# A change to a kernel

A Trainium2 kernel in raw Bass. Each change is traced through the code before it is run; then its result is given, and at the end why.

## The inputs

From the reference program:

~~~python
kernel_name = 'mk_adaln_d1_jaxref_r8_f7d8bc'
~~~

The reference program's inputs, by name, type and shape:

~~~text
L0_attn_x: float32 [16, 512, 128]
L0_attn_Win: float32 [128, 256]
L0_attn_bin_: float32 [256]
L0_attn_Bp: float32 [256, 16]
L0_attn_Cp: float32 [16, 256]
L0_attn_Dp: float32 [256]
L0_attn_Wout: float32 [256, 128]
L0_attn_bout: float32 [128]
L0_ffn_Wr: float32 [128, 8]
L0_ffn_br: float32 [8]
L0_ffn_W1: float32 [8, 128, 512]
L0_ffn_b1: float32 [8, 512]
L0_ffn_g1: float32 [8, 512]
L0_ffn_be1: float32 [8, 512]
L0_ffn_W2: float32 [8, 512, 128]
L0_ffn_b2: float32 [8, 128]
L0_ffn_g2: float32 [8, 128]
L0_ffn_be2: float32 [8, 128]
L0_c: float32 [16, 128]
L0_wmod: float32 [128, 768]
~~~

## The kernel

This version passes the check below. Parts that the changes do not touch are left out, as marked.

~~~python
from contextlib import ExitStack
import concourse.bass as bass
from concourse import mybir
def adaln_ssm_moe_kernel(nc, x_in, win_in, bin_in, bp_in, cp_in, dp_in, wout_in, bout_in, wr_in, br_in,
                         w1_in, b1_in, g1_in, be1_in, w2_in, b2_in, g2_in, be2_in, c_in, wmod_in, out):
    F32, F32R, BF16 = mybir.dt.float32, mybir.dt.float32r, mybir.dt.bfloat16
    I32, U32 = mybir.dt.int32, mybir.dt.uint32
    ALU = mybir.AluOpType
    ACT = mybir.ActivationFunctionType
    AX = mybir.AxisListType.X
    B, L, D = x_in.shape
    P = 128
    J = L // P
    T = B * L
    NT = T // P
    DI, NS = bp_in.shape
    CI = DI // P
    E, _, F = w1_in.shape
    CF = F // P
    TOPK = 2
    EPS = 1e-5
    DECAY = 0.9
    REGION = T + P
# ... lines 24 to 30 stand in the diff
    ROUND1 = (ROUND1_BATCHES * J * TOPK * P - E * (P - 1)) // P
    ROUND2 = EXPERT_TILES - ROUND1
    assert ROUND1 % 8 == 0 and GROUP_ENDS[-1] == B and max(ROUND1, ROUND2) <= P
    assert D == P and B % 8 == 0 and E * CF == 4 * J * TOPK
    x_v = x_in.rearrange("b l d -> (b l) d").rearrange("(n p) d -> p n d", p=P)
    out_v = out.rearrange("b l d -> (b l) d").rearrange("(n p) d -> p n d", p=P)
    rows_d = nc.dram_tensor("expert_rows", (SPARE + NSPARE * P, ROW), F32, kind="Internal").ap()
    results_d = nc.dram_tensor("expert_results", (TOPK * T, D), F32, kind="Internal").ap()
    results_v = results_d.rearrange("(n p k) d -> p n (k d)", p=P, k=TOPK)
# ... lines 40 to 42 left out
    with ExitStack() as ctx:
        def sb(name, shape, dt=F32):
            return ctx.enter_context(nc.sbuf_tensor(name, shape, dt))
        def sem(name):
            return ctx.enter_context(nc.semaphore(name))
        bank = [ctx.enter_context(nc.psum_tensor(f"bank{n}", [P, 512], F32)) for n in range(8)]
        X = sb("X", [P, NT, D])
        W1hi = sb("W1hi", [P, E, F], F32R)
        W1lo = sb("W1lo", [P, E, F], F32R)
        W2 = sb("W2", [P, E * CF, D])
        SLOTS = 8
        shifts = sb("shifts", [P, SLOTS, 3 * D])
        shifts_flat = shifts[:].rearrange("p n d -> p (n d)")
        gb_rows = sb("gb_rows", [P, B, D])
        win = sb("win", [P, DI])
# ... lines 58 to 64 stand in the diff
        dcol = sb("dcol", [P, CI])
        boutc = sb("boutc", [P, 1])
# ... lines 67 to 72 left out
        RESULTS = 8
# ... lines 74 to 92 left out
        b1hi = sb("b1hi", [E, F], F32R)
        b1_parts = sb("b1_parts", [P, E, F], F32R)
# ... lines 95 to 101 stand in the diff
        eps = sb("eps", [P, 1])
        root_of_eps = sb("root_of_eps", [P, 1])
# ... lines 104 to 107 left out
        token = sb("token", [P, NT])
        padding = sb("padding", [P, ROW])
# ... lines 110 to 126 left out
        nm = [sb(f"nm_{q}", [P, 2 * J]) for q in range(2)]
        ve12, sq12, hv12, rs12, nm12 = [sb(f"{name}_12", [P, 2, J]) for name in ("ve", "sq", "hv", "rs", "nm")]
# ... lines 129 to 135 stand in the diff
        besti = [sb(f"besti_{q}", [P, J, 8], U32) for q in range(2)]
        hot = [sb(f"hot_{q}", [P, J, TOPK, E]) for q in range(2)]
        hots = [sb(f"hots_{q}", [P, J + 1, E], BF16) for q in range(2)]
        region = sb("region", [P, E], BF16)
        placed = [sb(f"placed_{q}", [P, J, TOPK, E]) for q in range(2)]
        slot = [sb(f"slot_{k}", [P, J, TOPK], I32) for k in range(RING)]
        GROUPS = len(GROUP_ENDS)
        EE = GROUPS * E
        cnt = sb("cnt", [P, EE])
        cnt_i = sb("cnt_i", [P, GROUPS, E], I32)
# ... lines 146 to 152 stand in the diff
        W1E = 2
        w1_raw = [shifts_flat[:, q * W1E * F:(q + 1) * W1E * F].rearrange("p (e f) -> p e f", e=W1E) for q in range(2)]
# ... lines 155 to 158 left out
        past = sb("past", [P, EE])
        hop = sb("hop", [P, EE])
        full = sb("full", [P, E + EE])
        own_turn = sb("own_turn", [P, 1])
        spread = sb("spread", [P, 2, P])
        tile_e = sb("tile_e", [P, EXPERT_TILES])
        experts = sb("experts", [P, EXPERT_TILES], I32)
        tile_row = sb("tile_row", [P, EXPERT_TILES], I32)
        hrow = [sb(f"hrow_{n}", [P, ROW])[:] for n in range(SLOTS)]
# ... lines 168 to 179 left out
        VS = 8
        vs = [wmod[:, (2 + n) * D:(3 + n) * D] for n in range(4)] + [sb(f"vs_{n}", [P, D])[:] for n in range(4, VS)]
        second_gains = [t[0:E, :] for t in vs[VS - 2:]]
# ... lines 183 to 189 stand in the diff
        EARLY = EXPERT_TILES // 8 + 1 - EARLY_TURN
        FIRST_COMBINED = 50
        GB_PARTS = 4
# ... lines 193 to 198 stand in the diff
            return FIRST_COMBINED + 2 * (b * J + j)
        def pieces_at(i):
            return [(b, j) for b in range(EARLY) for j in range(J) if piece_tile(b, j) == i]
        assert all(tiles_for(b) + 11 <= piece_tile(b, 0) for b in range(EARLY))
# ... lines 203 to 207 left out
        shift_rows += [of[:, n * 3 * D:(n + 1) * 3 * D] for of in (xi_flat[1], mix_flat) for n in range(2)]
# ... lines 209 to 213 left out
        def pair_uses(i):
            return sum(pair(m) == pair(i) for m in range(min(i // 2 * 2 + 2, EXPERT_TILES)))
# ... lines 216 to 220 left out
        def last_user(i):
            return max((m for m in range(i) if ring(m) == ring(i)), default=None)
# ... lines 223 to 236 left out
        small_loaded = sem("small_loaded")
# ... lines 238 to 249 left out
        (n1_ready, t1_done, h1T_ready, xi0_done, xi1_done, xi0_ready, xi1_ready, z_done,
# ... lines 251 to 260 stand in the diff
        newton = [[sem(f"{what}{n}_ready") for what in ("sq", "hv", "rs")] for n in range(2)]
        cube_ready = sem("cube_ready")
        stats_ready, first_stats_ready, first_mv_ready = sem("stats_ready"), sem("first_stats_ready"), sem("first_mv_ready")
        rows_stored = [sem(f"rows_stored{k}") for k in range(RING)]
        sums_done, sums_copied, sums_stored, sums_loaded, w2_ready = (
            sem("sums_done"), sem("sums_copied"), sem("sums_stored"), sem("sums_loaded"), sem("w2_ready"))
        count_done, counts_ready, table_step, spread_ready, spread_done, table_ready, padding_stored = (
            sem("count_done"), sem("counts_ready"), sem("table_step"), sem("spread_ready"), sem("spread_done"),
            sem("table_ready"), sem("padding_stored"))
        hrow_loaded = [sem(f"hrow_loaded{n}") for n in range(SLOTS)]
        (t3_done, h3hi_ready, h3lo_ready, h_done, r_ready, tr_done, rT_ready, y_done, stf_ready, v0_ready, v_ready, sty_ready,
         vg_ready, vs_ready, y_ready, target_ready) = [sem(n) for n in (
# ... lines 273 to 275 left out
        results_stored = [sem(f"pair_of_results_stored{n}") for n in range(RESULTS)]
# ... lines 277 to 281 left out
        lead_ready, half_gate_ready, gates_ready, last_y_ready = sem("lead_ready"), sem("half_gate_ready"), sem("gates_ready"), sem("last_y_ready")
# ... lines 283 to 287 left out
        def on(i, n):
            return not isinstance(i, int) or 0 <= i < n
# ... lines 290 to 311 left out
        def tiles(b):
            return bass.ds(b * J, J)
        @block.sync
        def _(sp):
# ... lines 316 to 319 left out
            sp.dma_start(win[:], win_in).then_inc(small_loaded, 16)
            sp.dma_start(wout[:], wout_in.rearrange("(c p) d -> p c d", p=P)).then_inc(small_loaded, 16)
            sp.dma_start(bp[:], bp_in.rearrange("(c p) s -> p c s", p=P)).then_inc(small_loaded, 16)
            sp.dma_start(cp[:], cp_in).then_inc(small_loaded, 16)
# ... lines 324 to 330 stand in the diff
            sp.dma_start(be1r[:], be1_in.rearrange("e (c p) -> (e c) p", p=P)).then_inc(gains_loaded, 16)
# ... lines 332 to 357 left out
            sp.dma_start(means[:, 0:E, :], sums_d[1:2].broadcast_to([P, E, D])).then_inc(sums_loaded, 16)
# ... lines 359 to 361 left out
            sp.dma_start(b1_parts[0:1, :, :].bitcast(F32), b1hi[:].bitcast(F32)).then_inc(b1_stored, 16)
            sp.dma_start(b1_parts[1:2, :, :].bitcast(F32), b1lo[:].bitcast(F32)).then_inc(b1_stored, 16)
            sp.wait_ge(dve_setup, SETUP_PADDING)
            for n in range(NSPARE):
                sp.dma_start(rows_d[SPARE + n * P:SPARE + (n + 1) * P, :], padding[:]).then_inc(spare_stored, 16)
# ... lines 367 to 375 left out
            row_of, expert_of = {}, {}
# ... lines 377 to 390 left out
            for k in range(RING):
                sp.wait_ge(rows_stored[k], stored(ROUND1_BATCHES, k))
            def load_rows(i, n):
                sp.dma_start(hrow[n], rows_d[bass.ds(row_of[i], P), :]).then_inc(hrow_loaded[n], 16)
            SHIFT_LAG = SLOTS // 2
            def load_shifts(i):
                if i % AT_ONCE == 0:
# ... lines 398 to 405 stand in the diff
                    load_row_numbers(i)
                sp.wait_ge(t3_done, i + 1 - SLOTS)
                sp.wait_ge(target_ready, i + 1 - SLOTS)
# ... lines 409 to 415 left out
            def store_padding(e):
# ... lines 417 to 422 left out
                sp.dma_start(rows_d[bass.ds(count_of[e] + e * REGION, P), :], padding[:]).then_inc(padding_stored, 16)
# ... lines 424 to 431 left out
            for k in range(RING):
                sp.wait_ge(rows_stored[k], stored(B, k))
            def results_of(tiles_stored):
                for n in range(RESULTS):
                    last = max(i for i in range(tiles_stored) if pair(i) == n)
                    sp.wait_ge(results_stored[n], 16 * pair_uses(last))
            def load_early(b):
# ... lines 439 to 442 left out
                sp.dma_start(early01[b % 2], results_v[:, tiles(b), :]).then_inc(early_loaded[b % 2], 16)
            def store_early(b):
                sp.wait_ge(early_out_ready, (b + 1) * J)
                sp.dma_start(out_v[:, tiles(b), :], X[:, tiles(b), :]).then_inc(out_stored, 16)
# ... lines 447 to 467 left out
            def load_late(b):
                results_of(tiles_for(b))
                sp.dma_start(late01[b], results_v[:, tiles(b), :]).then_inc(late_loaded[b], 16)
# ... lines 471 to 482 left out
            def store_late(b):
                sp.wait_ge(late_out_ready, b - EARLY + 1)
                sp.dma_start(out_v[:, tiles(b), :], X[:, tiles(b), :]).then_inc(out_stored, 16)
# ... lines 486 to 498 left out
        def _(pool):
            nc.gpsimd.iota(offs[:], pattern=[[1, P]], base=0, channel_multiplier=-1).then_inc(pool_consts, 1)
            nc.gpsimd.iota(iota_ei[:], pattern=[[1, E]], base=0, channel_multiplier=0).then_inc(pool_consts, 1)
            nc.gpsimd.iota(token_i[:], pattern=[[TOPK * P, NT]], base=0, channel_multiplier=TOPK).then_inc(pool_consts, 1)
# ... lines 503 to 506 left out
            for n in range(E // W1E):
# ... lines 508 to 514 left out
                for m in range(PIECES):
                    cut = slice(m * width, (m + 1) * width)
                    pool.wait_ge(w1hi_ready, n * PIECES + m + 1)
                    ins = nc.gpsimd.tensor_tensor(W1lo[:, part, cut], w1_raw[n % 2][:, :, cut], W1hi[:, part, cut], ALU.subtract)
                ins.then_inc(w1lo_ready, 1)
            def rows_of(b):
                pool.wait_ge(rows_ready, b + 1)
                pool.wait_ge(ids_ready, b + 1)
                pool.wait_ge(slot_ready, b + 1)
                pool.nop(nofuse=True)
# ... lines 525 to 564 stand in the diff
                    pool.wait_ge(gb_loaded, 16 * GB_PARTS)
# ... lines 566 to 568 left out
                                        ALU.mult).then_inc(early_gb_ready, 1)
            def early_out_of(b, j):
# ... lines 571 to 584 stand in the diff
                for b, j in pieces_at(i - 1):
# ... lines 586 to 594 stand in the diff
                early_gb_of(EARLY - 1, j)
            for j in range(J):
                early_out_of(EARLY - 1, j)
        @block.scalar
        def _(act):
            act.wait_ge(c_loaded, 16)
# ... lines 601 to 607 stand in the diff
                act.wait_ge(dve_setup, SETUP_PADDING)
                nc.scalar.activation(b1hi[:], b1f[:], ACT.Copy).then_inc(act_setup, 1)
                nc.scalar.activation(onesr[:], onesf[:], ACT.Copy).then_inc(act_setup, 1)
# ... lines 611 to 616 left out
            def mixer_step(s, q, e, k):
# ... lines 618 to 622 left out
                if on(s - 2, B):
                    act.wait_ge(t2_done, s - 1)
                    nc.scalar.activation(h2T[q][:], bank[6][:], ACT.Identity, bias=mod[:, 3, bass.ds(s - 2, 1)],
                                         scale=mod[:, 4, bass.ds(s - 2, 1)]).then_inc(h2T_ready, 1)
# ... lines 627 to 641 left out
                if on(s - 2, B):
                    act.wait_ge(back_done, s - 1)
# ... lines 644 to 651 stand in the diff
                                         scale=mod[:, 2, bass.ds(s, 1)]).then_inc(mix_ready, 1)
                if on(s - 1, B):
                    normalise(s - 1, n2[1 - q], 0, rs[q], nm[q], range(J // 2, J)).then_inc(n2_ready, 1)
# ... lines 655 to 676 left out
            def transposed_r(s, q):
                act.wait_ge(tr_done, s)
                nc.scalar.activation(rT[1 - q][:], bank[3 * q][:], ACT.Copy).then_inc(rT_ready, 1)
            def expert_step(s, n):
                q = n % 2
                if on(s + 1, EXPERT_TILES):
                    act.wait_ge(t3_done, s + 2)
                    nc.scalar.activation(h3hi[1 - q][:], bank[7 - q][:, 0:P], ACT.Copy).then_inc(h3hi_ready, 1)
# ... lines 685 to 691 left out
                if on(s - 3, EXPERT_TILES):
                    act.wait_ge(v0_ready, s - 2)
                    if on(s - 5, EXPERT_TILES):
                        act.wait_ge(vg_ready, s - 4)
# ... lines 696 to 706 stand in the diff
                    act.wait_ge(mve_ready, s)
# ... lines 708 to 715 left out
            def write_late(b):
                act.wait_ge(late_total_done, b - EARLY + 1)
                nc.scalar.activation(X[:, tiles(b), :], late_total[b], ACT.Copy).then_inc(late_out_ready, 1)
# ... lines 719 to 727 left out
        def _(dve):
            vec = nc.vector
            done = [0]
            def mark(ins):
                ins.then_inc(dve_setup, 1)
                done[0] += 1
            dve.wait_ge(pool_consts, 5)
            vec.tensor_scalar(ident[:], offs[:], 0.0, None, ALU.is_equal)
# ... lines 736 to 738 left out
            vec.tensor_copy(token[:], token_i[:])
            vec.tensor_scalar(own_tile[:], offs[:, 0:1], -1.0, None, ALU.mult)
            vec.memset(begin_row[:, EE:EE + 1], float(SPARE))
            vec.memset(hots[0][:, J, :], 0.0)
# ... lines 743 to 753 stand in the diff
            assert done[0] == SETUP_CT
            def first_mods():
# ... lines 756 to 760 left out
                mark(vec.tensor_scalar(mod[:, 4, :], m[:, 4, :], 1.0, None, ALU.add))
                assert done[0] == SETUP_MOD
# ... lines 763 to 774 left out
            def gains_setup():
                dve.wait_ge(pe_setup, 4)
                vec.tensor_copy(g1T[:], bank[7][:, 0:E * CF])
                vec.tensor_scalar(be1_g1m[:, :, 1], bank[7][:, 0:E * CF], 1.0 / F, None, ALU.mult)
                mark(vec.tensor_copy(be1_g1m[:, :, 0], bank[7][:, E * CF:2 * E * CF]))
                assert done[0] == SETUP_SUMS
                dve.wait_ge(act_setup, 2)
                mark(vec.tensor_tensor(b1lo[:], b1f[:], b1hi[:], ALU.subtract))
                assert done[0] == SETUP_END
# ... lines 784 to 786 left out
            def table_step_done(ins):
# ... lines 788 to 794 stand in the diff
            def own_sums(parts):
                vec.tensor_reduce(own_e[:], past[:, 0:parts], axis=AX, op=ALU.add)
                table_step_done(vec.tensor_reduce(own_hop[:], hop[:, 0:parts], axis=AX, op=ALU.add))
            def own_first_row():
                table_step_done(vec.scalar_tensor_tensor(own_row[:], own_tile[:], float(P), own_hop[:], ALU.mult, ALU.add))
            def spread_out():
                vec.tensor_scalar(spread[:, 0, :], ident[:], own_e[:], None, ALU.mult)
                ins = vec.tensor_scalar(spread[:, 1, :], ident[:], own_row[:], None, ALU.mult)
# ... lines 803 to 832 left out
            def round2_table(n):
# ... lines 834 to 858 left out
                if n == 8:
                    passed(EE)
                if n == 9:
                    own_sums(EE)
                if n == 10:
                    vec.tensor_reduce(own_turn[:], past[:, E - 1:EE - E:E], axis=AX, op=ALU.add)
                    own_first_row()
                if n == 11:
                    vec.tensor_tensor(own_row[:], own_row[:], begin_row[:, 0:1], ALU.add)
                    table_step_done(vec.scalar_tensor_tensor(own_e[:], own_turn[:], -float(E), own_e[:], ALU.mult, ALU.add))
# ... lines 869 to 875 stand in the diff
            def first_stats(b, j):
# ... lines 877 to 910 left out
            def scale_w2(s, m):
                n = (s - W2_FROM) * W2_PIECES + m
                if 0 <= n < E * CF:
                    if n == 0:
                        dve.wait_ge(sums_loaded, 16)
                    ins = vec.scalar_tensor_tensor(W2[:, n:n + 1, :], W2[:, n:n + 1, :], g1T[:, n:n + 1],
# ... lines 917 to 925 left out
            def mixer_step(s, q, e, k):
# ... lines 927 to 931 left out
                k3 = (k - 3) % RING
# ... lines 933 to 940 left out
                    copy_sums(0)
# ... lines 942 to 949 stand in the diff
                round1_table(s, 0)
                if on(c, B):
                    dve.wait_ge(logit_ready, c + 1)
                    dve.nop(nofuse=True)
                    for j in range(J):
                        ins = vec.max(best[:, c * J + j, :], logit[p][:, j, :])
                    ins.then_inc(best_ready, 1)
                scale_w2(s, 1)
                round1_table(s, 1)
                if on(c, B):
                    dve.wait_ge(best_ready, c + 1)
                    dve.nop(nofuse=True)
                    for j in range(J):
                        ins = vec.max_index(besti[p][:, j, :], best[:, c * J + j, :], logit[p][:, j, :])
# ... lines 964 to 966 left out
                if on(c, B):
                    dve.wait_ge(besti_ready, c + 1)
                    vec.tensor_tensor(
                        hot[p][:], iota_e[:].rearrange("p (a b e) -> p a b e", a=1, b=1).broadcast_to([P, J, TOPK, E]),
                        besti[p][:, :, 0:TOPK].rearrange("p j (k o) -> p j k o", o=1).broadcast_to([P, J, TOPK, E]),
# ... lines 972 to 978 stand in the diff
                    xa = X[:, tiles(a), :]
# ... lines 980 to 986 stand in the diff
                    for j in range(J):
# ... lines 988 to 1029 left out
                if any_norm:
# ... lines 1031 to 1033 left out
                    if on(s - 3, B):
                        dve.wait_ge(n2_ready, s - 2)
# ... lines 1036 to 1043 left out
                if on(c, B):
                    dve.wait_ge(rank_done, c + 1)
                    if c in GROUP_ENDS[:-1]:
                        vec.tensor_copy(cnt_i[:, GROUP_ENDS.index(c), :], bank[7][:, COUNTS])
# ... lines 1048 to 1054 stand in the diff
                    first_mv(s + 3)
                refine(0)
# ... lines 1057 to 1061 left out
                if on(c, B):
                    dve.wait_ge(placed_ready, c + 1)
                    with nc.allow_low_precision(reason="one whole number below 2**24 and zeros"):
                        vec.tensor_reduce(slot[k3][:], placed[p][:], axis=AX, op=ALU.add).then_inc(slot_ready, 1)
# ... lines 1066 to 1077 left out
            dve.wait_ge(small_loaded, 16 * 9)
# ... lines 1079 to 1090 left out
            mark(ins)
            assert done[0] == SETUP_MIX
# ... lines 1093 to 1096 left out
            dve.wait_ge(best_ready, B)
            vec.tensor_tensor(lead[:], best[:, :, 0], best[:, :, 1], ALU.subtract).then_inc(lead_ready, 1)
            dve.wait_ge(table_ready, 1)
            def target_of(i, n):
# ... lines 1101 to 1113 stand in the diff
                k3 = ring(s - 3)
# ... lines 1115 to 1117 left out
                vec.scalar_tensor_tensor(wide(v0[p]), wide(bank[4 + p][:, 0:D]), rse[q][:, 0:1],
                                         wide(shift_rows[k3][:, 0:D]), ALU.mult, ALU.add).then_inc(v0_ready, 1)
            def reciprocals(s, p):
                both = norms(s - 1)
                dve.wait_ge(sde_ready, s - 1)
                if on(s - 7, LAST_SHIFTED):
                    dve.wait_ge(vs_ready, s - 6)
                vec.reciprocal(rse[p][:, both], sde[p][:, both]).then_inc(rse_ready, 1)
            def scaled(s, p):
                vec.scalar_tensor_tensor(wide(vg[p][:]), wide(v[p][:]), mve[p][:, 1, 0:1], wide(shift_rows[ring(s - 5)][:, D:2 * D]),
                                         ALU.subtract, ALU.mult).then_inc(vg_ready, 1)
                if s - 5 >= LAST_SHIFTED:
                    last_y(s - 5, p)
            def value_stats(s, q):
                dve.wait_ge(v_ready, s - 3)
                dve.nop(nofuse=True)
                vec.bn_stats(sty[q][:], v[q][:]).then_inc(sty_ready, 1)
# ... lines 1135 to 1162 left out
            def expert_step(s, n):
# ... lines 1164 to 1167 left out
                if s == TABLE2_STEPS + 1:
                    dve.wait_ge(spread_done, 2)
# ... lines 1170 to 1203 left out
            def early_sum(b, j):
# ... lines 1205 to 1207 left out
                ins = vec.scalar_tensor_tensor(ysum[b % 2][:, j, :], early01[b % 2][:, j, D:2 * D],
                                               gate[:, 1, b * J + j:b * J + j + 1], y0g[b % 2][:, j, :], ALU.mult, ALU.add)
                ins.then_inc(early_sum_ready, 1)
            def late_sum(b, groups):
                for j in groups:
                    dve.wait_ge(early_y0g_ready, b * J + j + 1)
                    ins = vec.scalar_tensor_tensor(late_sums[b][:, j, :], late01[b][:, j, D:2 * D],
# ... lines 1215 to 1229 left out
            for h in range(2):
# ... lines 1231 to 1234 left out
                vec.tensor_tensor(late_sums[LAST][:, part, :], late_sums[LAST][:, part, :],
                                  gb_rows[:, LAST:B, :].broadcast_to([P, HALF, D]), ALU.mult).then_inc(last_gb_ready, 1)
# ... lines 1237 to 1239 left out
        def _(pe):
            mm, tr = nc.tensor.matmul, nc.tensor.transpose
            pe.wait_ge(dve_setup, SETUP_PADDING)
            pe.wait_ge(act_setup, 1)
            tr(bank[0][:, 0:B], c_act[:], ident[0:B, 0:B]).then_inc(pe_setup, 1)
# ... lines 1245 to 1252 left out
            mm(bank[4][0:B, D:2 * D], cT[:], wmod[:, 5 * D:6 * D], start=True, stop=True).then_inc(pe_setup, 1)
            keep_busy(3)
            pe.wait_ge(small_loaded, 16 * 9)
# ... lines 1256 to 1259 left out
            def gains():
                pe.wait_ge(gains_loaded, 48)
                tr(bank[7][:, 0:E * CF], g1r[:], ident[0:E * CF, 0:E * CF])
                tr(bank[7][:, E * CF:2 * E * CF], be1r[:], ident[0:E * CF, 0:E * CF]).then_inc(pe_setup, 1)
# ... lines 1264 to 1274 left out
            def transpose_batch(to, of):
                for j in range(J):
                    ins = tr(bank[to][:, j * P:(j + 1) * P], of(j), ident[:])
                return ins
            def mixer_step(s, q, e, k):
                p = 1 - q
                if on(s, B):
                    pe.wait_ge(h1T_ready, s + 1)
                    mm(bank[1][:], win[:, 0:P], h1T[q][:], start=True, stop=True).then_inc(xi0_done, 1)
                    mm(bank[2][:], win[:, P:2 * P], h1T[q][:], start=True, stop=True).then_inc(xi1_done, 1)
# ... lines 1285 to 1287 left out
                if on(s - 2, B):
                    pe.wait_ge(n2_ready, s - 1)
                    if on(s - 3, B):
# ... lines 1291 to 1304 stand in the diff
                        mm(acc[:, j + 1:J, :], ones[:], hots[p][:, j:j + 1, :].broadcast_to([P, J - 1 - j, E]),
# ... lines 1306 to 1308 left out
                    mm(acc, ones[:], hots[p][:, J:J + 1, :].broadcast_to([P, J, E]),
# ... lines 1310 to 1312 left out
                if on(s, B):
                    pe.wait_ge(xi0_ready, s + 1)
                    mm(bank[3][:], wz[:, 0, :], xi[q][:, 0, :], start=True, stop=False)
                    pe.wait_ge(xi1_ready, s + 1)
                    mm(bank[3][:], wz[:, 1, :], xi[q][:, 1, :], start=False, stop=False)
                    mm(bank[3][:, 1:L], wv[:, 0, :], xi[q][:, 0, 0:L - 1], start=False, stop=False)
                    mm(bank[3][:, 1:L], wv[:, 1, :], xi[q][:, 1, 0:L - 1], start=False, stop=True).then_inc(z_done, 1)
# ... lines 1320 to 1322 left out
                if on(s - 2, B):
                    pe.wait_ge(h2T_ready, s - 1)
# ... lines 1325 to 1333 stand in the diff
                if on(s - SUMS_FROM, E):
# ... lines 1335 to 1337 left out
            pe.wait_ge(x1_ready, B)
            mm(bank[5][:, 0:E], ones[:], hots[B % 2][:, J, :], start=True, stop=True).then_inc(count_done, 1)
            pe.wait_ge(placed_ready, B)
            pe.wait_ge(rows_ready, B)
# ... lines 1342 to 1346 left out
            def load_expert(i):
                _, values = nc.values_load_multi_w_load_instructions(
                    experts[0:1, i:i + 1], engines=(mybir.EngineType.PE,), min_val=0, max_val=E - 1,
                    skip_runtime_bounds_check_because="a count of experts, cut off at E - 1")
                expert_of[i] = values[0]
            def expert_step(s, n):
                q, p = n % 2, 1 - n % 2
# ... lines 1354 to 1360 stand in the diff
                    pe.wait_ge(h3lo_ready, s + 1)
                    if on(s - 2, EXPERT_TILES):
                        pe.wait_ge(r_ready, s - 1)
                    mm(h, onesr[:], b1_parts[:, bass.ds(e, 1), :], start=True, stop=False)
                    mm(h, h3hi[q][:], W1hi[:, bass.ds(e, 1), :], start=False, stop=False)
                    mm(h, h3hi[q][:], W1lo[:, bass.ds(e, 1), :], start=False, stop=False)
                    mm(h, h3lo[q][:], W1hi[:, bass.ds(e, 1), :], start=False, stop=True).then_inc(h_done, 1)
                if on(s + 1, EXPERT_TILES):
                    load_expert(s + 1)
                if on(s - 1, EXPERT_TILES):
                    pe.wait_ge(r_ready, s)
                    for ch in range(CF):
                        ins = tr(bank[3 * q][:, ch * P:(ch + 1) * P], r[p][:, ch * P:(ch + 1) * P], ident[:])
                    ins.then_inc(tr_done, 1)
                if on(s - 2, EXPERT_TILES):
                    e2 = expert_of[s - 2]
                    acc = bank[4 + q][:, 0:D].rearrange("p (o d) -> p o d", o=1)
                    pe.wait_ge(rT_ready, s - 1)
                    if on(s - 4, EXPERT_TILES):
# ... lines 1380 to 1386 stand in the diff
                    ins.then_inc(y_done, 1)
# ... lines 1388 to 1392 left out
            for b in range(EARLY, LAST):
                mm(late_total[b], ident[:], X[:, tiles(b), :], start=True, stop=False)
            for b in range(EARLY, LAST):
                pe.wait_ge(late_gb_ready, b - EARLY + 1)
                mm(late_total[b], ident[:], late_sums[b], start=False, stop=True).then_inc(late_total_done, 1)
# ... lines 1398 to 1416 left out
~~~

## The check

Each version is built for the chip and then run in the instruction-level simulator with its race detector on. The run must end, and the outputs must be finite and agree with the reference within bounds. A version can fail by a data race, a semaphore race, a deadlock, NaN or inf, wrong values, a read of memory that it has not written, or a refusal by the build. The simulator fills memory that was never written with NaN and refuses most reads of bytes that still belong to an earlier tile.

## Change 1, to the kernel above

~~~diff
--- before.py
+++ after.py
@@ -24,7 +24,10 @@
     EXPERT_TILES = TOPK * NT + E - 1
     SPARE = E * REGION
     NSPARE = EXPERT_TILES - TOPK * NT
-    ROW = D + 2
+    TAGS = 2
+    ROW = TAGS + D
+    TOKEN, EXPERT, H = slice(0, 1), slice(1, 2), slice(TAGS, TAGS + D)
+    LOGITS = slice(TAGS + D, TAGS + D + E)
     NOWHERE = 65536.0
     ROUND1_BATCHES = 4
     GROUP_ENDS = (ROUND1_BATCHES, 7, 10, 13, 14, 15, 16)
@@ -58,7 +61,6 @@
         wout = sb("wout", [P, CI, D])
         wz = sb("wz", [P, CI, D])
         wv = sb("wv", [P, CI, D])
-        wr = sb("wr", [P, E])
         br = sb("br", [P, E])
         wmod = sb("wmod", [P, 6 * D])
         bcol = sb("bcol", [P, CI])
@@ -95,7 +97,9 @@
         onesr = sb("onesr", [P, P], F32R)
         onesf = sb("onesf", [P, P])
         offs = sb("offs", [P, P], I32)
-        ident = sb("ident", [P, P])
+        WIDE = P + E
+        ident_wr = sb("ident_wr", [P, WIDE])
+        ident, wr = ident_wr[:, 0:P], ident_wr[:, P:WIDE]
         before = sb("before", [P, P], BF16)
         ones = sb("ones", [P, P], BF16)
         decay = sb("decay", [P, L])
@@ -129,7 +133,7 @@
         n2 = [sb(f"n2_{q}", [P, J, D]) for q in range(2)]
         h2T = [sb(f"h2T_{q}", [P, L]) for q in range(2)]
         RING = 5
-        rows_ring = sb("rows_ring", [P, RING, J, ROW])
+        rows_ring = sb("rows_ring", [P, RING, J, TAGS + WIDE])
         rows = [rows_ring[:, k, :, :] for k in range(RING)]
         logit = [sb(f"logit_{q}", [P, J, E]) for q in range(2)]
         best = sb("best", [P, NT, 8])
@@ -146,7 +150,6 @@
         nt_i = sb("nt_i", [P, EE], I32)
         nt_f = sb("nt_f", [P, EE])
         ends = sb("ends", [P, EE])
-        ones_e = sb("ones_e", [P, EE])
         jump = sb("jump", [P, EE])
         step_of = sb("step_of", [P, EE])
         begin_row = sb("begin_row", [P, EE + 1])
@@ -183,7 +186,11 @@
         TARGETS = 32
         target = [sb(f"target_{n}", [P, 1], I32) for n in range(TARGETS)]
         gate = sb("gate", [P, TOPK, NT])
-        COUNTS = slice(2 * J * E, 2 * J * E + E)
+        ACC = slice(WIDE, WIDE + J * E)
+        COUNTS = slice(WIDE + J * E, WIDE + J * E + E)
+        TABLE = WIDE + J * E + E
+        back = bank[6][:, 0:(J - 1) * WIDE].rearrange("p (j c) -> p j c", c=WIDE)
+        back_last = bank[7][:, 0:WIDE].rearrange("p (j c) -> p j c", c=WIDE)
         y0g = n1
         ysum = n2
         EARLY_TURN = 6
@@ -193,6 +200,13 @@
         LAST = B - 1
         HALF = J // 2
         LAST_SHIFTED = EXPERT_TILES - 5
+        DIRECT = range(8, 48)
+        def direct(i):
+            return i in DIRECT or i >= LAST_SHIFTED
+        def added_on_vector(i):
+            return sum(direct(m) for m in range(i + 1))
+        def added_on_gpsimd(i):
+            return sum(not direct(m) for m in range(i + 1))
         def tiles_for(b):
             return GROUP_ENDS[[b < end for end in GROUP_ENDS].index(True)] * J * TOPK + E - 1
         def piece_tile(b, j):
@@ -251,10 +265,10 @@
          scan_ready, mix_ready, mix_done) = [sem(n) for n in (
              "n1_ready", "t1_done", "h1T_ready", "xi0_done", "xi1_done", "xi0_ready", "xi1_ready", "z_done",
              "scan_ready", "mix_ready", "mix_done")]
-        (x1_ready, n2_ready, t2_done, h2T_ready, back_done, logit_done, rows_ready, logit_ready, best_ready,
+        (x1_ready, n2_ready, t2_done, h2T_ready, back_done, rows_ready, logit_ready, best_ready,
          besti_ready, hot_ready, hots_ready, carry_ready, rank_done, placed_ready, slot_ready,
          ids_ready) = [sem(n) for n in (
-             "x1_ready", "n2_ready", "t2_done", "h2T_ready", "back_done", "logit_done", "rows_ready", "logit_ready",
+             "x1_ready", "n2_ready", "t2_done", "h2T_ready", "back_done", "rows_ready", "logit_ready",
              "best_ready", "besti_ready", "hot_ready", "hots_ready", "carry_ready", "rank_done",
              "placed_ready", "slot_ready", "ids_ready")]
         mv_ready, ve_ready, guess_ready, nm_ready = [sem(n) for n in ("mv_ready", "ve_ready", "guess_ready", "nm_ready")]
@@ -324,7 +338,7 @@
             sp.dma_start(bcol[:], bin_in.rearrange("(c p) -> p c", p=P), allow_slow_non_contiguous=True).then_inc(small_loaded, 16)
             sp.dma_start(dcol[:], dp_in.rearrange("(c p) -> p c", p=P), allow_slow_non_contiguous=True).then_inc(small_loaded, 16)
             sp.dma_start(boutc[:], bout_in.rearrange("(p o) -> p o", o=1), allow_slow_non_contiguous=True).then_inc(small_loaded, 16)
-            sp.dma_start(wr[:], wr_in).then_inc(small_loaded, 16)
+            sp.dma_start(wr, wr_in).then_inc(small_loaded, 16)
             sp.dma_start(br[:], br_in.rearrange("(o e) -> o e", o=1).broadcast_to([P, E])).then_inc(small_loaded, 16)
             sp.dma_start(X[:, J:NX, :], x_v[:, J:NX, :]).then_inc(x_loaded[0], 16)
             sp.dma_start(g1r[:], g1_in.rearrange("e (c p) -> (e c) p", p=P)).then_inc(gains_loaded, 16)
@@ -398,8 +412,10 @@
                     load_expert_numbers(i)
                 if i == SLOTS:
                     sp.wait_ge(b1_stored, 32)
-                if last_user(i) is not None:
-                    sp.wait_ge(y_ready, last_user(i) + 1)
+                if last_user(i) is not None and direct(last_user(i)):
+                    sp.wait_ge(last_y_ready, added_on_vector(last_user(i)))
+                elif last_user(i) is not None:
+                    sp.wait_ge(y_ready, added_on_gpsimd(last_user(i)))
                 sp.dma_start(shift_rows[ring(i)], shifts_d[bass.ds(expert_of[i], 1), :].broadcast_to([P, 3 * D])).then_inc(shifts_loaded[shift_lane(i)], 16)
             def load_next(i):
                 if i % AT_ONCE == 0:
@@ -525,40 +541,36 @@
             def store_rows(q, n):
                 nc.gpsimd.indirect_dma_start(
                     out=rows_d, out_offset=bass.IndirectOffsetOnAxis(ap=slot[q][:, n // TOPK, n % TOPK:n % TOPK + 1], axis=0),
-                    in_=rows[q][:, n // TOPK, :], in_offset=None).then_inc(rows_stored[q], 16)
+                    in_=rows[q][:, n // TOPK, 0:ROW], in_offset=None).then_inc(rows_stored[q], 16)
             def store_batch(b, q):
                 rows_of(b)
                 for n in range(J * TOPK):
                     store_rows(q, n)
             def add_shift(i):
                 k = ring(i)
-                pool.wait_ge(vs_ready, i + 1)
+                pool.wait_ge(vs_ready, added_on_gpsimd(i))
                 if last_user(i) is not None:
                     pool.wait_ge(results_stored[k // 2], 16 * pair_uses(last_user(i)))
                 nc.gpsimd.tensor_tensor(wide(y[k]), wide(vs[i % VS]), wide(shift_rows[k][:, 2 * D:3 * D]), ALU.add).then_inc(y_ready, 1)
             def store_results(i):
                 k = ring(i)
                 pool.wait_ge(target_ready, i + 1)
-                if i >= LAST_SHIFTED:
-                    pool.wait_ge(last_y_ready, i + 1 - LAST_SHIFTED)
+                if direct(i):
+                    pool.wait_ge(last_y_ready, added_on_vector(i))
                 else:
-                    pool.wait_ge(y_ready, i + 1)
+                    pool.wait_ge(y_ready, added_on_gpsimd(i))
                 pool.nop(nofuse=True)
                 nc.gpsimd.indirect_dma_start(
                     out=results_d, out_offset=bass.IndirectOffsetOnAxis(ap=target[i % TARGETS][:], axis=0),
                     in_=y[k], in_offset=None, bounds_check=TOPK * T - 1, oob_is_err=False,
                 ).then_inc(results_stored[k // 2], 16)
-            for b in range(B - 2):
+            for b in range(B - 1):
                 store_batch(b, b % RING)
-            rows_of(B - 2)
-            for n in range(J * TOPK):
-                store_rows((B - 2) % RING, n)
-                if n % 2 == 1:
-                    add_shift(n // 2)
             rows_of(B - 1)
             for n in range(J * TOPK):
                 store_rows((B - 1) % RING, n)
-                add_shift(J + n)
+                if n < DIRECT[0]:
+                    add_shift(n)
             def early_gb_of(b, j):
                 pool.wait_ge(early_sum_ready, b * J + j + 1)
                 if b == 0 and j == 0:
@@ -571,14 +583,10 @@
                 x_part = X[:, b * J + j:b * J + j + 1, :]
                 pool.wait_ge(early_gb_ready, b * J + j + 1)
                 nc.gpsimd.tensor_tensor(x_part, x_part, early_gb[b % 2][:, j:j + 1, :], ALU.add).then_inc(early_out_ready, 1)
-            ADDED = J + J * TOPK
-            for i in range(J):
+            assert DIRECT[0] <= J * TOPK and DIRECT[-1] < FIRST_COMBINED
+            for i in range(DIRECT[-1] + 1):
                 store_results(i)
-            for i in range(ADDED, ADDED + ADDED // 2):
-                add_shift(i)
-                for n in range(2):
-                    store_results(J + 2 * (i - ADDED) + n)
-            BEHIND = ADDED + ADDED // 2
+            BEHIND = DIRECT[-1] + 1
             for i in range(BEHIND, LAST_SHIFTED):
                 for b, j in pieces_at(i):
                     early_gb_of(b, j)
@@ -586,9 +594,8 @@
                     if b < EARLY - 1:
                         early_out_of(b, j)
                 add_shift(i)
-                if i == BEHIND:
-                    store_results(i - 2)
-                store_results(i - 1)
+                if i > BEHIND:
+                    store_results(i - 1)
             for i in range(LAST_SHIFTED - 1, EXPERT_TILES):
                 store_results(i)
             for j in range(J):
@@ -601,7 +608,7 @@
             nc.scalar.activation(c_act[:], c_sb[:], ACT.Silu).then_inc(act_setup, 1)
             act.wait_ge(dve_setup, SETUP_PADDING)
             for e in range(E):
-                ins = nc.scalar.activation(b1_parts[:, e, :], padding[:, 0:1].broadcast_to([P, F]), ACT.Copy)
+                ins = nc.scalar.activation(b1_parts[:, e, :], padding[:, TAGS:TAGS + 1].broadcast_to([P, F]), ACT.Copy)
             ins.then_inc(b1_zeroed, 1)
             def split_b1():
                 act.wait_ge(gains_loaded, 48)
@@ -644,8 +651,8 @@
                     k2 = (k - 2) % RING
                     if on(s - 2 - RING, B):
                         act.wait_ge(rows_stored[k2], stored(s - 2, k2))
-                    nc.scalar.activation(rows[k2][:, :, 0:D], bank[6][:].rearrange("p (j d) -> p j d", j=J),
-                                         ACT.Copy).then_inc(rows_ready, 1)
+                    nc.scalar.activation(rows[k2][:, 0:J - 1, TAGS:], back, ACT.Copy)
+                    nc.scalar.activation(rows[k2][:, J - 1:J, TAGS:], back_last, ACT.Copy).then_inc(rows_ready, 1)
                 if on(s, B):
                     act.wait_ge(scan_ready, s + 1)
                     nc.scalar.activation(mixT[q][:], scan[q][:], ACT.Identity, bias=ga_bout[:, bass.ds(s, 1)],
@@ -696,11 +703,11 @@
                     nc.scalar.activation(v[1 - q][:], v0[1 - q], ACT.Relu).then_inc(v_ready, 1)
                 if on(s - 1, EXPERT_TILES) and s < EXPERT_TILES:
                     transposed_r(s, q)
-                if on(s - 6, LAST_SHIFTED):
+                if on(s - 6, EXPERT_TILES) and not direct(s - 6):
                     act.wait_ge(vg_ready, s - 5)
                     act.wait_ge(rse_ready, s - 2)
-                    if on(s - 6 - VS, EXPERT_TILES):
-                        act.wait_ge(y_ready, s - 5 - VS)
+                    if on(s - 6 - VS, EXPERT_TILES) and not direct(s - 6 - VS):
+                        act.wait_ge(y_ready, added_on_gpsimd(s - 6 - VS))
                     nc.scalar.activation(vs[(s - 6) % VS], vg[q][:], ACT.Copy, scale=rse[q][:, 1:2]).then_inc(vs_ready, 1)
                 if on(s - 1, EXPERT_TILES) or on(s - 4, EXPERT_TILES):
                     both = norms(s)
@@ -743,11 +750,10 @@
             vec.tensor_scalar(region[0:P // 2, :], iota_ei[0:P // 2, :], float(REGION // P - 1), None, ALU.mult)
             vec.tensor_scalar(region[P // 2:P, :], iota_ei[P // 2:P, :], float(REGION // P + 1), None, ALU.mult)
             vec.memset(onesf[:], 1.0)
-            vec.memset(ones_e[:], 1.0)
             vec.memset(eps[:], EPS)
             mark(vec.memset(padding[:], 0.0))
             dve.wait_ge(dve_setup, 1)
-            mark(vec.memset(padding[:, D:D + 1], NOWHERE))
+            mark(vec.memset(padding[:, TOKEN], NOWHERE))
             assert done[0] == SETUP_PADDING
             dve.wait_ge(pe_setup, 1)
             mark(vec.tensor_copy(cT[:], bank[0][:, 0:B]))
@@ -788,7 +794,7 @@
                 ins.then_inc(table_step, 1)
                 ticks[0] += 1
             def ends_of(parts):
-                table_step_done(vec.tensor_tensor_scan(ends[:, 0:parts], ones_e[:, 0:parts], nt_f[:, 0:parts], 0.0, ALU.mult, ALU.add))
+                table_step_done(vec.tensor_tensor_scan(ends[:, 0:parts], onesf[:, 0:parts], nt_f[:, 0:parts], 0.0, ALU.mult, ALU.add))
             def passed(parts):
                 vec.tensor_scalar(past[:, 0:parts], ends[:, 0:parts], own_tile[:], None, ALU.is_le)
                 table_step_done(vec.scalar_tensor_tensor(hop[:, 0:parts], ends[:, 0:parts], own_tile[:], jump[:, 0:parts], ALU.is_le, ALU.mult))
@@ -869,7 +875,7 @@
                 if n == 12:
                     spread_out()
             def write_table(of, begin, end):
-                tile_of, row_of = of[:, P:P + end - begin], of[:, 2 * P:2 * P + end - begin]
+                tile_of, row_of = of[:, TABLE:TABLE + end - begin], of[:, TABLE + P:TABLE + P + end - begin]
                 vec.tensor_copy(tile_e[:, begin:end], tile_of)
                 vec.tensor_scalar(experts[:, begin:end], tile_of, float(E - 1), None, ALU.min)
                 vec.tensor_scalar(tile_row[:, begin:end], row_of, 0.0, float(SPARE + (NSPARE - 1) * P), ALU.max, ALU.min).then_inc(table_ready, 1)
@@ -942,8 +948,8 @@
                 if s == SUMS_FROM + E:
                     copy_sums(1)
                 if on(c, B):
-                    dve.wait_ge(logit_done, c + 1)
-                    vec.tensor_tensor(logit[p][:], bank[7][:, 0:J * E].rearrange("p (j e) -> p j e", j=J),
+                    dve.wait_ge(rows_ready, c + 1)
+                    vec.tensor_tensor(logit[p][:], rows[k3][:, :, LOGITS],
                                       br[:].rearrange("p (o e) -> p o e", o=1).broadcast_to([P, J, E]),
                                       ALU.add).then_inc(logit_ready, 1)
                 scale_w2(s, 0)
@@ -972,7 +978,7 @@
                         ALU.is_equal).then_inc(hot_ready, 1)
                     if on(c - RING, B):
                         dve.wait_ge(rows_stored[k3], stored(c, k3))
-                    vec.tensor_copy(rows[k3][:, :, D], token[:, tiles(c)])
+                    vec.tensor_copy(rows[k3][:, :, 0], token[:, tiles(c)])
                     dve.wait_ge(hot_ready, c + 1)
                     vec.tensor_tensor(hots[p][:, 0:J, :], hot[p][:, :, 0, :], hot[p][:, :, 1, :], ALU.add).then_inc(hots_ready, 1)
                 if on(a, B):
@@ -980,7 +986,7 @@
                     dve.wait_ge(mix_done, s)
                     vec.tensor_tensor(xa, xa, bank[5][:].rearrange("p (j d) -> p j d", j=J), ALU.add).then_inc(x1_ready, 1)
                 if on(c, B):
-                    vec.tensor_copy(rows[k3][:, :, D + 1], besti[p][:, :, 0]).then_inc(ids_ready, 1)
+                    vec.tensor_copy(rows[k3][:, :, 1], besti[p][:, :, 0]).then_inc(ids_ready, 1)
                 if on(a, B):
                     dve.wait_ge(x1_ready, s)
                     dve.nop(nofuse=True)
@@ -1048,7 +1054,7 @@
                     if c == TABLE1_WRITTEN:
                         write_table(bank[7], 0, ROUND1)
                     vec.tensor_tensor(placed[p][:], hot[p][:],
-                                      bank[7][:, J * E:2 * J * E].rearrange("p (j o e) -> p j o e", j=J, o=1)
+                                      bank[7][:, ACC].rearrange("p (j o e) -> p j o e", j=J, o=1)
                                       .broadcast_to([P, J, TOPK, E]), ALU.mult).then_inc(placed_ready, 1)
                 cube()
                 if following:
@@ -1101,13 +1107,14 @@
                 dve.wait_ge(hrow_loaded[n], (i + SLOTS - n) * (16 // SLOTS))
                 if i >= TARGETS:
                     dve.wait_ge(results_stored[pair(i - TARGETS)], 16 * pair_uses(i - TARGETS))
-                vec.tensor_scalar(target[i % TARGETS][:], hrow[n][:, D + 1:D + 2], tile_e[:, i:i + 1],
-                                  hrow[n][:, D:D + 1], ALU.not_equal, ALU.add).then_inc(target_ready, 1)
+                vec.tensor_scalar(target[i % TARGETS][:], hrow[n][:, EXPERT], tile_e[:, i:i + 1],
+                                  hrow[n][:, TOKEN], ALU.not_equal, ALU.add).then_inc(target_ready, 1)
             def last_y(i, p):
                 k = ring(i)
                 dve.wait_ge(vg_ready, i + 1)
                 dve.wait_ge(rse_ready, i + 4)
-                dve.wait_ge(results_stored[k // 2], 16 * pair_uses(last_user(i)))
+                if last_user(i) is not None:
+                    dve.wait_ge(results_stored[k // 2], 16 * pair_uses(last_user(i)))
                 vec.scalar_tensor_tensor(wide(y[k]), wide(vg[p][:]), rse[p][:, 1:2], wide(shift_rows[k][:, 2 * D:3 * D]),
                                          ALU.mult, ALU.add).then_inc(last_y_ready, 1)
             def values(s, q, p):
@@ -1291,14 +1298,14 @@
                         pe.wait_ge(rows_ready, s - 2)
                     transpose_batch(6, lambda j: n2[q][:, j, :]).then_inc(t2_done, 1)
                 if on(s - 3, B):
-                    acc = bank[7][:, J * E:2 * J * E].rearrange("p (j e) -> p j e", j=J)
+                    acc = bank[7][:, ACC].rearrange("p (j e) -> p j e", j=J)
                     pe.wait_ge(hots_ready, s - 2)
                     if isinstance(s, int) and s - 3 in GROUP_ENDS[:-1]:
                         pe.wait_ge(carry_ready, s - 3)
                         mm(bank[7][:, COUNTS], ones[:], hots[p][:, J, :], start=True, stop=True)
                     if isinstance(s, int) and s - 3 == TABLE1_WRITTEN:
                         pe.wait_ge(spread_ready, 1)
-                        mm(bank[7][:, P:3 * P], onesf[:], spread[:].rearrange("p t i -> p (t i)"), start=True, stop=True).then_inc(spread_done, 1)
+                        mm(bank[7][:, TABLE:TABLE + 2 * P], onesf[:], spread[:].rearrange("p t i -> p (t i)"), start=True, stop=True).then_inc(spread_done, 1)
                     mm(acc, before[:], hots[p][:, 0:J, :], start=True, stop=False)
                     mm(acc, ones[:], region[:].rearrange("p (o e) -> p o e", o=1).broadcast_to([P, J, E]), start=False, stop=False)
                     for j in range(J - 1):
@@ -1325,9 +1332,9 @@
                     if on(s - 3, B):
                         pe.wait_ge(placed_ready, s - 2)
                     for j in range(J):
-                        ins = mm(bank[7][:, j * E:(j + 1) * E], h2T[q][:, j * P:(j + 1) * P], wr[:], start=True, stop=True)
-                    ins.then_inc(logit_done, 1)
-                    transpose_batch(6, lambda j: h2T[q][:, j * P:(j + 1) * P]).then_inc(back_done, 1)
+                        ins = mm(back[:, j, :] if j < J - 1 else back_last[:, 0, :], h2T[q][:, j * P:(j + 1) * P], ident_wr[:],
+                                 start=True, stop=True)
+                    ins.then_inc(back_done, 1)
                 if isinstance(s, int) and s == -1:
                     gains()
                     keep_busy(3)
@@ -1354,7 +1361,7 @@
                 if on(s + 1, EXPERT_TILES):
                     row_slot = (n + 1) % SLOTS
                     pe.wait_ge(hrow_loaded[row_slot], (s + 1 + SLOTS - row_slot) * (16 // SLOTS))
-                    tr(bank[6 + p][:, 0:P], hrow[row_slot][:, 0:D], ident[:]).then_inc(t3_done, 1)
+                    tr(bank[6 + p][:, 0:P], hrow[row_slot][:, H], ident[:]).then_inc(t3_done, 1)
                 if on(s, EXPERT_TILES):
                     e = expert_of[s]
                     h = bank[1 + q][:].rearrange("p (o f) -> p o f", o=1)
@@ -1380,7 +1387,7 @@
                         pe.wait_ge(v0_ready, s - 3)
                     if s == TABLE2_STEPS:
                         pe.wait_ge(spread_ready, 2)
-                        mm(bank[5][:, P:3 * P], onesf[:], spread[:].rearrange("p t i -> p (t i)"), start=True, stop=True).then_inc(spread_done, 1)
+                        mm(bank[5][:, TABLE:TABLE + 2 * P], onesf[:], spread[:].rearrange("p t i -> p (t i)"), start=True, stop=True).then_inc(spread_done, 1)
                     for ch in range(CF):
                         ins = mm(acc, rT[q][:, ch * P:(ch + 1) * P], W2[:, bass.ds(e2 * CF + ch, 1), :],
                                  start=(ch == 0), stop=(ch == CF - 1))
~~~

### Trace

1. Hunks in order.
- ROW becomes TAGS + D = 130 with the tags first (TOKEN, EXPERT, H, LOGITS).
- `wr` leaves its own tensor. `ident_wr` [P, WIDE] holds `ident` and `wr`.
- `rows_ring` widens to TAGS + WIDE columns. `ones_e` goes.
- Bank 7 columns are re-cut: ACC, COUNTS, TABLE. `back` is in bank 6 and `back_last` in bank 7.
- DIRECT = range(8, 48), `direct`, `added_on_vector` and `added_on_gpsimd` appear.
- Semaphore `logit_done` goes. `wr` is loaded through the new AP.
- `load_shifts` waits by new counts. `store_rows` stores 0:ROW. `add_shift` and `store_results` use new counts, and the gpsimd schedule is rewritten.
- `b1_parts` is zeroed from padding column 2.
- Two ACT copies fill the rows. The ACT `vs` step skips direct tiles.
- The padding tag moves. The scan uses `onesf`. `write_table` uses TABLE. Logits come from `rows`. The tags go to columns 0 and 1.
- `placed` reads ACC. `target` reads EXPERT and TOKEN. `last_y` guards its wait.
- PE: ACC, the TABLE matmuls, the fused back/logit matmul, and the transpose from H.

2. Sizes. F fits one bank, and `E * CF == 4 * J * TOPK` agrees with E = 8, CF = 4, J = 4. GROUP_ENDS gives B = 16, so T = 8192, NT = 64 and EXPERT_TILES = 128 + 7 = 135. WIDE = 136, ACC = 136..168, COUNTS = 168..176, TABLE = 176, and TABLE + 2P = 432. `back` takes 3 * 136 = 408 columns. All are below 512 fp32, so every matmul stays in one bank. SBUF growth is 5 * 4 * 8 * 4 = 640 bytes less 224 for `ones_e`, which is small.

3. Fused matmul. The stationary operand is `h2T[q][:, j*P:(j+1)*P]`, 128 by 128. The moving operand is `ident_wr[:]`, 128 by 136, both fp32. The output `back[:, j, :]` is 128 by 136 in PSUM, which is legal. Who writes `ident_wr`? Columns 0:128 come from `vec.tensor_scalar(ident[:], ...)` and 128:136 from `sp.dma_start(wr, wr_in)` counted in `small_loaded`. PE passes `pe.wait_ge(small_loaded, 16 * 9)` and `pe.wait_ge(dve_setup, SETUP_PADDING)` first. Closed.

4. Bank 7 conflict between the ACT read of `back_last` and others? PE writes it after `pe.wait_ge(placed_ready, s - 2)`, so the DVE reads of batch s-3 (COUNTS, table, ACC) are over. The next PE write into bank 7 is behind `pe.wait_ge(hots_ready, s - 2)` one step on. DVE issues `hots` for that batch after its `dve.wait_ge(rows_ready, c + 1)` and the chain from logit. The second ACT copy carries `rows_ready`, and the Trainium skill's PSUM page describes the ScalarE queue as strict FIFO. After the mixer, `pe.wait_ge(rows_ready, B)` stands before the expert steps. Closed.

5. Bits in bank 7. COUNTS and TABLE are written with start=True before the first `acc` matmul. Its start=True clears bits but not data, by the Trainium skill's PSUM page, and the later `acc` matmuls accumulate only in ACC. The single back matmuls accumulate nothing. Closed.

6. Rows. ACT writes columns 2..137, DVE writes 0 and 1, and the DMA reads 0..129. Reuse of a ring slot waits `rows_stored[k2]`. The stores of the older batch waited `slot_ready`, which DVE issues after that batch's logit read. `target` takes token column 0 and expert column 1. Padding has NOWHERE in column 0 and zeros elsewhere, so `padding[:, TAGS:TAGS + 1]` is zero. `onesf` has 128 columns against EE = 56. Closed.

7. Expert phase, tiles 0..7. ACT makes `vs` at step i + 6, gpsimd runs `add_shift(i)` with `added_on_gpsimd(i)` = i + 1, and `vs_ready` reaches 8 at ACT step 13. These counts agree.

8. Tile 8. ACT runs the `vs` step under `on(s - 6, EXPERT_TILES) and not direct(s - 6)`. At s = 14, s - 6 = 8 is direct and skipped. It stays skipped to s = 53 (tile 47). The ninth increment of `vs_ready` therefore comes at ACT step 54, for tile 48.

9. Who waits on `vs_ready` by tile number? In `reciprocals(s, p)`, which no hunk touches:
`if on(s - 7, LAST_SHIFTED): dve.wait_ge(vs_ready, s - 6)`.
LAST_SHIFTED = 130. At s = 14 it asks for 8, which is met. At s = 15, s - 7 = 8 is inside 0..129 and it asks for 9. Only ACT step 54 can supply that.

10. Can ACT reach step 54 with DVE stopped in step 15? ACT at each step waits `act.wait_ge(v0_ready, s - 2)` and, for Relu reuse, `act.wait_ge(vg_ready, s - 4)`. At s = 54 these need `v0_ready` 52 and `vg_ready` 50. DVE issues both in its own steps, one per tile (`values` for tile s-3, `scaled` for tile s-5). With DVE held in step 15 they stay near 13 and 11. ACT therefore stops a few steps later. The cycle is DVE step 15 → ACT step 54 → DVE.

11. Who computes y for tiles 8..47? gpsimd calls `add_shift` only for 0..7 and from BEHIND = 48. `store_results(8)` waits `pool.wait_ge(last_y_ready, added_on_vector(8))`, value 1. The call to `last_y` is still under
`if s - 5 >= LAST_SHIFTED: last_y(s - 5, p)`,
so the first call is for tile 130, at DVE step 135. The body of `expert_step` on DVE is partly left out, but no hunk alters it.

12. Does that alone hang, apart from step 9? gpsimd stands at `store_results(8)` before any `add_shift(48)`. `load_shifts` for the next user of a ring slot held by tile 8 waits `last_y_ready` ≥ 1 on the sync queue, and `values` needs later shift rows. DVE step 135 also needs `target` of tiles ≥ 40, which waits for `results_stored` of tiles ≥ 8. That is `if i >= TARGETS: dve.wait_ge(results_stored[pair(i - TARGETS)], ...)`, whose stores never issue. This is a second closed cycle.

13. Remaining places. The new guard `if last_user(i) is not None` in `last_y` changes nothing for the tiles that reach it. ACT's reuse wait for tile 48 is skipped because `direct(40)` holds. The older `vs` user of that slot would be tile 0, whose ordering would matter only if the run came that far.

14. Weighing. The fused matmul, the row layout and the bank 7 columns hold on the printed lines. The direct path is half wired: the counting of `vs_ready`, `y_ready` and `last_y_ready` moved to the new scheme, but `reciprocals` and `scaled` still use tile numbers and `LAST_SHIFTED`. The DVE wait for `vs_ready` 9 at step 15 cannot be met on any schedule, and the gpsimd wait for `last_y_ready` 1 is stuck too. No race was found before that point. The forecast is a hang early in the expert phase.

Verdict before the run: it deadlocks (chance of passing: 3 in 100).

### Result

The version deadlocked.

~~~text
DeadlockException: Deadlock detected!
simulate(): machine quiescent with 13 timeline(s) still parked — deadlock:
  Core 0: DVE waits for ACT, ACT waits for DVE.
  Core 0: DVE is stuck at I-8580 (Reciprocal, kernel.py:1132): vs_ready (Sem218) is 8 and must be >= 9. ACT I-5542 (Activation, kernel.py:711) would add 1, but comes 240 instructions after I-5104, where ACT is stuck; 81 more instructions would add to it.
  Core 0: ACT is stuck at I-5104 (Activation, kernel.py:703): vg_ready (Sem217) is 10 and must be >= 11. DVE I-8581 (TensorScalarPtr, kernel.py:1134) would add 1, but comes 1 instruction after I-8580, where DVE is stuck; 124 more instructions would add to it.
  Core 0: SP is s
~~~

## Trying a fix

Steps 9 and 10 found this: DVE's Reciprocal at `vs_ready` 8 of 9, ACT at `vg_ready` 10 of 11. Step 11 adds the missing `last_y` calls. `reciprocals` must count only GpSimd tiles, and `scaled` must serve every direct tile. The SP line is cut off.

~~~diff
--- before.py
+++ after.py
@@ -1128,11 +1128,11 @@
                 both = norms(s - 1)
                 dve.wait_ge(sde_ready, s - 1)
-                if on(s - 7, LAST_SHIFTED):
-                    dve.wait_ge(vs_ready, s - 6)
+                if on(s - 7, EXPERT_TILES) and not direct(s - 7):
+                    dve.wait_ge(vs_ready, added_on_gpsimd(s - 7))
                 vec.reciprocal(rse[p][:, both], sde[p][:, both]).then_inc(rse_ready, 1)
             def scaled(s, p):
                 vec.scalar_tensor_tensor(wide(vg[p][:]), wide(v[p][:]), mve[p][:, 1, 0:1], wide(shift_rows[ring(s - 5)][:, D:2 * D]),
                                          ALU.subtract, ALU.mult).then_inc(vg_ready, 1)
-                if s - 5 >= LAST_SHIFTED:
+                if direct(s - 5):
                     last_y(s - 5, p)
             def value_stats(s, q):
~~~

Tile 48 now asks for `vs_ready` 9, and `last_y` supplies one `last_y_ready` per direct tile. For tiles 8 to 47 the readers of `vg` and `rse` are on DVE, as they already were from tile 130. The risk lies in left-out ring and step-order lines, and in a race or wrong value that the early hang hid; the matching counts outweigh it. Chance of passing: 88 in 100.

The patched version passed the check.

The run confirms that the two patched places are enough for the printed check; it was not run on a chip. The patch cures the fault: DVE waits only for the adds that ACT issues, and computes y for tiles 8..47 itself. It adds no new order beyond the change and gives up no part of it. The two hunks were not run apart, so neither is proven alone. The printed code shows no other place to mend.

## Why change 1 failed

The passing kernel had the same tile-numbered wait, which was met there because ACT issued one add for every tile 0..129.

The rule is in the code: a wait must count the adds actually issued. After the patch the remaining wait still orders ACT's reads of `rse`, and for direct tiles DVE reads it itself. A chip would hang too. The debugging page of the Trainium skill lists unsatisfiable semaphore waits as a cause.

The trace in hindsight. The forecast of a deadlock was right. Step 9 decided it.

Step 10 is false in "ACT therefore stops a few steps later": the wait that holds ACT is s - 4 = 11, at ACT's own step 15. In the same step the estimate for `vg_ready`, near 11, is one too high: it stays at 10, for tiles 0..9.

The result settles the cycle between DVE and ACT. The second stall of steps 11 and 12, `last_y` absent for tiles 8..47, is sound by the printed lines but was not run on its own; the patched version removes it through `if direct(s - 5)`. The figures 13 and 11 in step 10 depend on the order inside the DVE step. They, and the claim in step 12 that `values` needs later shift rows, rested partly on left-out lines.

To carry over. When a change moves some tiles of a pipeline to another engine and a semaphore then counts only the rest, check every wait on that semaphore, including those in untouched functions, and check that every tile moved still has a call that produces its result.
